# A change to a kernel

A Trainium2 kernel in raw Bass. Each change is traced through the code before it is run; then its result is given, and at the end why.

## The inputs

From the reference program:

~~~python
kernel_name = 'mk_decoder_preln_d4_seqx_r8_54ed21'
~~~

The reference program's inputs, by name, type and shape:

~~~text
x: float32 [4, 256, 256]
ctx_2048: float32 [4, 256, 256]
L0_attn_Wq: float32 [256, 512]
L0_attn_Wk: float32 [256, 256]
L0_attn_Wv: float32 [256, 256]
L0_attn_Wo: float32 [512, 256]
L0_ffn_up_kernel: float32 [256, 1024]
L0_ffn_up_bias: float32 [1024]
L0_ffn_down_kernel: float32 [1024, 256]
L0_ffn_down_bias: float32 [256]
L1_attn_ln1_g: float32 [256]
L1_attn_ln1_b: float32 [256]
L1_attn_ln2_g: float32 [256]
L1_attn_ln2_b: float32 [256]
L1_attn_tm_w: float32 [256]
L1_attn_tm_u: float32 [256]
L1_attn_tm_mu_r: float32 [256]
L1_attn_tm_mu_k: float32 [256]
L1_attn_tm_mu_v: float32 [256]
L1_attn_tm_Wr: float32 [256, 256]
L1_attn_tm_Wk: float32 [256, 256]
L1_attn_tm_Wv: float32 [256, 256]
L1_attn_tm_Wout: float32 [256, 256]
L1_attn_cm_mu_r: float32 [256]
L1_attn_cm_mu_k: float32 [256]
L1_attn_cm_Wr: float32 [256, 256]
L1_attn_cm_Wk: float32 [256, 256]
L1_attn_cm_Wv: float32 [256, 256]
L1_xattn_gamma: float32 []
L1_ffn_down_w: float32 [256, 128]
L1_ffn_down_b: float32 [128]
L1_ffn_up_w: float32 [128, 256]
L1_ffn_up_b: float32 [256]
L1_ffn_router_w: float32 [256, 8]
L1_ffn_router_b: float32 [8]
L1_ffn_shared_w1: float32 [128, 128]
L1_ffn_shared_b1: float32 [128]
L1_ffn_shared_w2: float32 [128, 128]
L1_ffn_shared_b2: float32 [128]
L1_ffn_core_w: float32 [256, 256]
L1_ffn_core_b: float32 [256]
L1_ffn_e0_w1: float32 [128, 128]
L1_ffn_e0_b1: float32 [128]
L1_ffn_e0_w2: float32 [128, 128]
L1_ffn_e0_b2: float32 [128]
L1_ffn_e1_w1: float32 [128, 256]
L1_ffn_e1_b1: float32 [256]
L1_ffn_e1_w2: float32 [256, 128]
L1_ffn_e1_b2: float32 [128]
L1_ffn_e2_w1: float32 [128, 384]
L1_ffn_e2_b1: float32 [384]
L1_ffn_e2_w2: float32 [384, 128]
L1_ffn_e2_b2: float32 [128]
L1_ffn_e3_w1: float32 [128, 512]
L1_ffn_e3_b1: float32 [512]
L1_ffn_e3_w2: float32 [512, 128]
L1_ffn_e3_b2: float32 [128]
L1_ffn_e4_w1: float32 [128, 128]
L1_ffn_e4_b1: float32 [128]
L1_ffn_e4_w2: float32 [128, 128]
L1_ffn_e4_b2: float32 [128]
L1_ffn_e5_w1: float32 [128, 256]
L1_ffn_e5_b1: float32 [256]
L1_ffn_e5_w2: float32 [256, 128]
L1_ffn_e5_b2: float32 [128]
L1_ffn_e6_w1: float32 [128, 384]
L1_ffn_e6_b1: float32 [384]
L1_ffn_e6_w2: float32 [384, 128]
L1_ffn_e6_b2: float32 [128]
L1_ffn_e7_w1: float32 [128, 512]
L1_ffn_e7_b1: float32 [512]
L1_ffn_e7_w2: float32 [512, 128]
L1_ffn_e7_b2: float32 [128]
L2_attn_wq: float32 [256, 256]
L2_attn_wk: float32 [256, 64]
L2_attn_wv: float32 [256, 64]
L2_attn_wo: float32 [256, 256]
L2_ffn_router_w: float32 [16, 256]
L2_ffn_w_gate: float32 [16, 256, 176]
L2_ffn_w_up: float32 [16, 256, 176]
L2_ffn_w_down: float32 [16, 176, 256]
L2_ffn_sh_gate: float32 [256, 704]
L2_ffn_sh_up: float32 [256, 704]
L2_ffn_sh_down: float32 [704, 256]
L2_ffn_sh_gate_w: float32 [256, 1]
L3_attn_wq: float32 [256, 256]
L3_attn_wk: float32 [256, 64]
L3_attn_wv: float32 [256, 64]
L3_attn_wo: float32 [256, 256]
L3_xattn_w: float32 [256]
L3_xattn_u: float32 [256]
L3_ffn_W_up: float32 [1024, 256]
L3_ffn_W_gate: float32 [1024, 256]
L3_ffn_W_down: float32 [256, 1024]
~~~

## The kernel

This version passes the check below. Parts that the changes do not touch are left out, as marked.

~~~python
from contextlib import ExitStack
import numpy as np
import concourse.bass as bass
from concourse import mybir
F32 = mybir.dt.float32
BF16 = mybir.dt.bfloat16
U32 = mybir.dt.uint32
ALU = mybir.AluOpType
ACT = mybir.ActivationFunctionType
AX = mybir.AxisListType.X
P = 128
B, T, D = 4, 256, 256
TT = B * T // P
KD = D // P
CH = 512
# ... lines 16 to 47 left out
    at, n = {}, 0
    for name, size in sizes.items():
        at[name] = (n, size)
# ... lines 51 to 73 left out
        at, n = C_AT[name]
# ... lines 75 to 79 left out
    for hd, paired in ((32, False), (8, True), (16, False)):
# ... lines 81 to 110 left out
def build_decoder(nc, x, ctx, wa, wb, wl, w2s, w2u, w2d, vec, rowv, const, out):
# ... lines 112 to 120 left out
    CXT = sb("CXT", [P, KD, B * T])
# ... lines 122 to 129 left out
    PS = es.enter_context(nc.psum_tensor("PS", [P, 8, 512], F32))
# ... lines 131 to 133 left out
    def part(store, at, name, k=None):
# ... lines 135 to 164 left out
    S = {n: sem(n) for n in names}
    done = dict.fromkeys(names, 0)
# ... lines 167 to 174 left out
    for name, (before, ended) in OVER.items():
        S[name] = S[before]
        done[name] = ended
    def link(eng, ins, name):
        done[name] += 1
        ins.then_inc(S[name], 1)
        eng.wait_ge(S[name], done[name])
    def loads(sp):
        half = TT // 2
        few = C_AT["cos32"][0]
        raw = sum(A_SIZES[n] for n in RAW_A)
        last = A_AT["wr"][0]
        first = A_AT["o0"][0]
        sp.dma_start(X[:, 0:half, :], tok(x)[:, 0:half, :]).then_inc(S["x_in0"], 16)
        sp.dma_start(CST[:, 0:few], const[:, 0:few]).then_inc(S["ident_in"], 16)
        sp.dma_start(X[:, half:TT, :], tok(x)[:, half:TT, :]).then_inc(S["x_in1"], 16)
# ... lines 191 to 209 left out
    def norm_steps(st, src, dst, dstT=None, first=False, rows=None, pre=None, copies=None, parts=None, tbank=None, begun=True):
        tag = str(nc.next_id())
        tmp = lambda name, shape: st.enter_context(nc.sbuf_tensor(name + tag, shape, F32))
# ... lines 213 to 237 left out
        def measure(dve, g):
# ... lines 239 to 244 left out
            for t in (2 * g, 2 * g + 1):
                dve.bn_stats(stats[:, t, :], src[:, t, :]).then_inc(S["stats"], 1)
# ... lines 247 to 249 left out
        def apply(dve, g):
# ... lines 251 to 253 left out
            for t in (2 * g, 2 * g + 1):
                dve.tensor_scalar(dst[:, t, :], src[:, t, :], mom[:, t, 0:1], rstd[:, t:t + 1],
                                  ALU.subtract, ALU.mult).then_inc(S["normed"], 1)
        def rest_of(dve, g):
            dve.wait_ge(S["part_first"], d["part_first"] + g + 1)
            dve.tensor_tensor(left(g), turned(g), split(0, g), ALU.subtract).then_inc(S["part_rest"], 1)
        def third(dve, g):
            dve.wait_ge(S["part_second"], d["part_second"] + g + 1)
            dve.tensor_tensor(split(2, g), left(g), split(1, g), ALU.subtract).then_inc(S["part_third"], 1)
# ... lines 263 to 296 left out
        def product(pe, g):
            lhs, rhs, nk = rows
            for t in (2 * g, 2 * g + 1):
                for k in range(nk):
                    last = pe.matmul(PS[:, 4 + g, t % 2 * D:(t % 2 + 1) * D], lhs(k, t), rhs(k), start=k == 0, stop=k == nk - 1)
                last.then_inc(S["o_proj"], 1)
# ... lines 303 to 314 left out
        return dict(begin=begin, root=root, copy=copy, measure=measure, apply=apply, vector=vector, scalar=scalar, tensor=tensor, product=product, turn=turn, columns=columns, tokens=tokens)
# ... lines 316 to 329 left out
    def capped_attention(QT, KT, V, wo, scale, softcap, after):
        UNITS = 4
        NQ = B * UNITS
        NPAIR = 2 * NQ
        d = dict(done)
        tag = str(nc.next_id())
        with ExitStack() as st:
            def tmp(name, shape, dt=F32):
                return st.enter_context(nc.sbuf_tensor(name + tag, shape, dt))
            PT = tmp("PT", [P, 6, 2, 512])
            RD = tmp("RD", [P, 2, T])
            RB = tmp("RB", [P, UNITS, T])
            ones8 = cst("cols8", 4)
            quad = lambda g: (g // UNITS, g % UNITS)
            scores = lambda p: PS[:, 2 * (p % 2):2 * (p % 2) + 2, 0:384]
            values = lambda g: PS[:, 4 + g % 2, 0:T]
            sums = lambda b: PS[:, 6 + b % 2, 0:T]
            outs = lambda b: PS[:, (7, 6, 6, 7)[b], :].rearrange("p (t n) -> p t n", t=2)
            with nc.Block() as block:
                @block.tensor
                def _(pe):
                    def score(p):
# ... lines 352 to 354 left out
                        for n in range(2):
                            for h in range(2):
# ... lines 357 to 359 left out
                                last = pe.matmul(scores(p)[:, h, n * T:n * T + T - n * P], k, q, start=True, stop=True,
                                                 skip_group_check=True, tile_position=(at, 0))
                        last.then_inc(S["cap_scores"], 1)
                    def product(g):
                        b, u = quad(g)
                        pe.wait_ge(S["cap_masked"], d["cap_masked"] + 2 * g + 2)
                        if g >= 2:
                            pe.wait_ge(S["cap_copied"], d["cap_copied"] + g - 1)
                        if u == 0 and b >= 2:
                            pe.wait_ge(S["cap_inv"], d["cap_inv"] + b - 1)
                        if u == 0 and b == 3:
                            pe.wait_ge(S["cap_added"], 1)
                        for what in range(2):
                            for n in range(2):
                                for s in range(4):
                                    at = 32 * s
                                    src = PT[:, (2 * g + s // 2) % 6, s % 2, n * T:n * T + T - n * P]
                                    if what == 0:
                                        lhs = V[:, 2 * b + n, (u // 2) * P + at:(u // 2) * P + at + 32]
                                        last = pe.matmul(values(g)[at:at + 32, n * P:T], lhs, src, start=n == 0, stop=n == 1,
                                                         skip_group_check=True, tile_position=(0, at))
                                    else:
                                        last = pe.matmul(sums(b)[at:at + 32, n * P:T], ones8[:, u, :], src,
                                                         start=u == 0 and n == 0, stop=u == UNITS - 1 and n == 1,
                                                         skip_group_check=True, tile_position=(0, at))
                        last.then_inc(S["cap_pv"], 1)
                    def out_product(b):
                        pe.wait_ge(S["cap_scaled"], d["cap_scaled"] + UNITS * (b + 1))
                        pe.wait_ge(S["cap_inv"], d["cap_inv"] + min(b + 2, B))
                        if b == 2:
                            pe.wait_ge(S["cap_added"], b)
                        for j in range(2):
                            t = 2 * b + j
                            for k in range(UNITS):
                                last = pe.matmul(outs(b)[:, j, :], QT[:, k, t * P:(t + 1) * P], wo[:, k, :],
                                                 start=k == 0, stop=k == UNITS - 1, skip_group_check=True)
# ... lines 396 to 398 left out
                    for g in range(NQ):
                        if g + 1 < NQ:
                            score(2 * g + 2)
                            score(2 * g + 3)
                        if g:
                            product(g - 1)
                        if g >= 10 and g % UNITS == 2:
                            out_product(g // UNITS - 2)
                    product(NQ - 1)
# ... lines 408 to 410 left out
                def _(act):
                    def tanh(p):
# ... lines 413 to 415 left out
                        act.activation(PT[:, p % 6, :, 0:384], scores(p), ACT.Tanh, scale=scale / softcap).then_inc(S["cap_tanh"], 1)
                    def exp(p):
                        act.wait_ge(S["cap_tanh"], d["cap_tanh"] + p + 1)
                        v = PT[:, p % 6, :, 0:384]
                        act.activation(v, v, ACT.Exp, scale=softcap).then_inc(S["cap_exp"], 1)
                    for g in range(NQ):
# ... lines 422 to 428 left out
                def _(pool):
                    def scaled(b):
                        for u in range(UNITS):
                            g = b * UNITS + u
# ... lines 433 to 435 left out
                            pool.tensor_tensor(o, o, RB[:, u, :], ALU.mult).then_inc(S["cap_scaled"], 1)
                    for p in range(NPAIR):
                        pool.wait_ge(S["cap_exp"], d["cap_exp"] + p + 1)
                        v = PT[:, p % 6].rearrange("p h (a n) -> p (h a) n", a=4)[:, 0:8:2, :]
# ... lines 440 to 445 left out
                def _(dve):
                    def add(b):
                        dve.wait_ge(S["cap_out"], b + 1)
                        v = X[:, 2 * b:2 * b + 2, :]
                        dve.tensor_tensor(v, outs(b), v, ALU.add).then_inc(S["cap_added"], 1)
                        if b < MEASURED:
                            dve.wait_ge(S["cap_added"], b + 1)
                            after["measure"](dve, b)
                    for g in range(NQ):
                        b, u = quad(g)
                        dve.wait_ge(S["cap_pv"], d["cap_pv"] + g + 1)
                        dve.tensor_copy(QT[:, u, b * T:(b + 1) * T], values(g)).then_inc(S["cap_copied"], 1)
                        if u == UNITS - 1:
                            dve.reciprocal(RD[:, b % 2], sums(b)).then_inc(S["cap_inv"], 1)
                            dve.wait_ge(S["cap_inv"], d["cap_inv"] + b + 1)
                            if b:
                                dve.wait_ge(S["cap_scaled"], d["cap_scaled"] + UNITS * b)
                            for v in range(UNITS):
                                dve.stream_shuffle(RB[:, v, :], RD[:, b % 2], [8 * v] * 32).then_inc(S["cap_wide"], 1)
                        if g >= 10 and g % UNITS == 2:
                            add(g // UNITS - 2)
                    add(B - 2)
                    add(B - 1)
            for name, k in (("cap_scores", NPAIR), ("cap_tanh", NPAIR), ("cap_exp", NPAIR), ("cap_masked", NPAIR),
                            ("cap_pv", NQ), ("cap_copied", NQ), ("cap_inv", B), ("cap_wide", NQ), ("cap_scaled", NQ)):
                done[name] += k
    def shifted_attention(hd, causal, scale, queries, keys, values, output, gamma=None, norm=None, ready=None, prepare=None,
# ... lines 473 to 475 left out
        UNITS = 2 * B
        NQ = UNITS * r
        W = 384 if causal else 512
        spans = [(0, T), (P if causal else 0, T)]
        d = dict(done)
        tag = str(nc.next_id())
        with ExitStack() as st:
            def tmp(name, shape, dt=F32):
                return st.enter_context(nc.sbuf_tensor(name + tag, shape, dt))
            PT = tmp("PT", [P, 3, 4, 512])
# ... lines 486 to 492 stand in the diff
                VM = tmp("VM", [P, 2, 2, r * (P + hd)])
                RI = tmp("RI", [P, 2, T])
            SIDE = 288
            TS = tmp("TS", [P, 2 * SIDE])
            IV = tmp("IV", [P, T // 32 * r])
            if causal:
# ... lines 499 to 501 left out
            ones = cst("cols32", 1)
            low, high = (cst("qm16")[:, j:j + 1] for j in range(2))
            place = lambda g: (g // r, g % r)
# ... lines 505 to 507 left out
            done["dve_chain"] += setup
            st_bank = lambda g, k: 4 + (4 * g + k) % 3
            st_slot = lambda k: (2, 3, 0, 1)[k]
            with nc.Block() as block:
# ... lines 512 to 516 left out
                def _(pe):
                    def score(g, half):
                        U, v = place(g)
                        if ready is not None and v == 0 and half == 0:
                            ready(pe, U)
                        if g:
                            if half == 0:
# ... lines 524 to 527 left out
                        steps = []
                        for m in (1, 0):
                            n = P * (m + 1) if causal else T
                            for s in slots[half]:
                                steps.append((m, s, n))
                        return U, v, steps
                    def score_step(g, U, v, m, s, n):
                        rows = slice(32 * s, 32 * s + 32)
                        return pe.matmul(PS[:, s, m * T:m * T + n], queries(U, v)[rows, m * P:(m + 1) * P],
                                         keys(U, v)[rows, 0:n], start=True, stop=True, skip_group_check=True,
                                         tile_position=(32 * s, 0))
                    def shifted_wait(g, half):
                        pair = 2 * g + half
                        if half == 0:
                            pe.wait_ge(S["at_shift"], d["at_shift"] + g + 1)
                        if pair >= 1:
                            pe.wait_ge(S["at_exp"], d["at_exp"] + 2 * pair - 1)
                    def shifted_step(g, half, n, j):
                        U, v = place(g)
                        k = 2 * half + j
                        s = st_slot(k)
                        rows = slice(32 * s, 32 * s + 32)
                        lo, hi = spans[n]
                        bank = PS[:, st_bank(g, k), n * T:n * T + hi - lo]
                        last = pe.matmul(bank, keys(U, v)[rows, n * P:(n + 1) * P], queries(U, v)[rows, lo:hi], start=n == 0,
                                         stop=r > 1, skip_group_check=True, tile_position=(32 * s, 0))
                        return last
                    def subtract_step(g, half, j):
                        k = 2 * half + j
                        s = st_slot(k)
                        rows = slice(32 * s, 32 * s + 32)
                        parts = MR[rows, g % 2].rearrange("p (a n) -> p a n", a=1).to_broadcast([32, 2, T])
                        return pe.matmul(PS[:, st_bank(g, k), :].rearrange("p (a n) -> p a n", a=2), onesb[rows], parts,
                                         start=False, stop=True, skip_group_check=True, tile_position=(32 * s, 0))
                    def both(gs, gt, half):
                        if gs is not None:
                            U, v, steps = score(gs, half)
                        if gt is not None:
                            shifted_wait(gt, half)
                        for n in range(2):
                            if gs is not None:
                                for (m, s, w) in steps[2 * n:2 * n + 2]:
                                    last_s = score_step(gs, U, v, m, s, w)
                            if gt is not None:
                                for j in range(2):
                                    last_t = shifted_step(gt, half, n, j)
                        if gt is not None and r == 1:
                            for j in range(2):
                                last_t = subtract_step(gt, half, j)
                        if gs is not None:
                            last_s.then_inc(S["at_scores"], 1)
                        if gt is not None:
                            last_t.then_inc(S["at_shifted"], 1)
# ... lines 581 to 587 stand in the diff
                            last = pe.transpose(turned[:, m * P:(m + 1) * P], MX[:, g % 2, m, :], identb[:] if r == 1 else ident)
                        last.then_inc(S["at_turned"], 1)
                    def product_both(g, n):
                        U, v = place(g)
                        h = order[v]
                        if n == 0:
                            if causal:
                                pe.wait_ge(S["at_masked"], d["at_masked"] + 2 * g + 2)
                            else:
                                pe.wait_ge(S["at_exp"], d["at_exp"] + 4 * g + 4)
                            if g == 0:
                                pe.wait_ge(S["at_blank"], d["at_blank"] + 1)
                            if v == 0:
                                pe.wait_ge(S["at_values"], d["at_values"] + 2 * U + 2)
                                if U:
                                    pe.wait_ge(S["at_copied"], d["at_copied"] + U)
                        side = h * hd // 16 * T
                        lo, hi = spans[n]
                        for s in range(4):
                            at = 32 * s
                            last = pe.matmul(PS[at:at + 32, 7, side + lo:side + hi], VM[:, U % 2, n, h * P + at:h * P + at + 32],
                                             PT[:, g % 3, s, n * T:n * T + hi - lo], start=v == 0 and n == 0,
# ... lines 610 to 632 stand in the diff
                        ahead = g + 2 if g + 2 < NQ else None
                        here = g if 0 <= g < NQ else None
                        both(ahead, here, 0)
                        if 0 <= g + 1 < NQ:
                            if g < 1:
# ... lines 638 to 647 stand in the diff
                    if after is not None:
                        for b in range(B):
                            pe.wait_ge(S["at_out"], d["at_out"] + 2 * (b + 1))
                            after["product"](pe, b)
                @block.vector
                def _(dve):
# ... lines 654 to 663 left out
                    def maxima(g, half):
                        dve.wait_ge(S["at_scores"], d["at_scores"] + 2 * g + half + 1)
                        ps = PS[:, 2 * half:2 * half + 2, :]
                        if causal:
                            for s in slots[half]:
# ... lines 669 to 673 left out
                            last.then_inc(S["at_max"], 1)
                            return
                        if r == 1:
                            mx = M4[:, g % 2].rearrange("p m s -> p s m")[:, 2 * half:2 * half + 2, :]
                        else:
                            mx = MX[:, g % 2].rearrange("p m (s c) -> p s m c", s=4)[:, 2 * half:2 * half + 2, :, spare(g)]
# ... lines 680 to 695 stand in the diff
                        if r == 1:
                            if g >= 2:
                                dve.wait_ge(S["at_shifted"], d["at_shifted"] + 2 * g - 2)
                            dve.tensor_copy(MR[:, g % 2], turned).then_inc(S["at_shift"], 1)
                        else:
                            q = queries(U, v)
                            dve.tensor_tensor(q, turned, q, ALU.add).then_inc(S["at_shift"], 1)
                    def invert(U):
                        dve.wait_ge(S["at_copied"], d["at_copied"] + U + 1)
                        iv = IV[:].rearrange("p (x o) -> p x o", o=1).to_broadcast([P, T // 32 * r, hd])
                        if r == 1:
                            o = OD[:, U % 2, T:2 * T]
                            dve.transpose(TS[:, 0:T], o).then_inc(S["at_flipped"], 1)
                            sums, inverse = TS[:, 0:T].rearrange("p (j c) -> p j c", c=32)[:, :, 0], IV[:]
                        else:
                            o = RI[:, U % 2]
                            dve.transpose(TS[:].rearrange("p (a x) -> p a x", a=2)[:, :, 0:T],
                                          OD[:, U % 2].rearrange("p (a n) -> p a n", a=2)).then_inc(S["at_flipped"], 1)
                            sums = TS[:, 16:16 + 2 * (SIDE - 16)].rearrange("p (a x) -> p a x", a=2)[:, :, 0:T].rearrange(
                                "p a (j c) -> p a j c", c=32)[:, :, :, 0:16:hd]
                            inverse = IV[:].rearrange("p (j a k) -> p a j k", a=2, k=r // 2)
                        dve.wait_ge(S["at_flipped"], d["at_flipped"] + 2 * U + 1)
                        dve.reciprocal(inverse, sums).then_inc(S["at_flipped"], 1)
                        dve.wait_ge(S["at_flipped"], d["at_flipped"] + 2 * U + 2)
                        dve.transpose(o, iv).then_inc(S["at_inv"], 1)
                    for g in range(-2, NQ + 2):
                        if 0 <= g + 1 < NQ:
# ... lines 723 to 728 stand in the diff
                                norm["apply"](dve, 2)
                            if norm is not None and g == -1:
# ... lines 731 to 737 stand in the diff
                            after["measure"](dve, b)
                @block.scalar
                def _(act):
                    def exp(g, k):
                        i = 4 * g + k
                        act.wait_ge(S["at_shifted"], d["at_shifted"] + 2 * g + k // 2 + 1)
                        if g >= 3:
                            act.wait_ge(S["at_pv"], d["at_pv"] + g - 2)
                        act.activation(PT[:, g % 3, st_slot(k), 0:W], PS[:, st_bank(g, k), 0:W], ACT.Exp, scale=scale
                                       ).then_inc(S["at_exp"], 1)
                    def copy(U):
                        act.wait_ge(S["at_pv"], d["at_pv"] + r * (U + 1))
                        if U >= 2:
                            act.wait_ge(S["at_out"], d["at_out"] + U - 1)
                        if gamma is None:
                            act.activation(OD[:, U % 2], PS[:, 7, :], ACT.Copy).then_inc(S["at_copied"], 1)
                        else:
                            act.activation(OD[:, U % 2, 0:T], PS[:, 7, 0:T], ACT.Copy, scale=gamma)
                            act.activation(OD[:, U % 2, T:2 * T], PS[:, 7, T:2 * T], ACT.Copy).then_inc(S["at_copied"], 1)
                    if norm is not None:
                        norm["scalar"](act, MEASURED)
                    for g in range(NQ + 1):
                        if g < NQ:
# ... lines 761 to 768 left out
                def _(pool):
                    def stage_values(U):
                        if U >= 2:
                            pool.wait_ge(S["at_pv"], d["at_pv"] + r * (U - 1))
                        for n in range(2):
                            pool.tensor_copy(
                                VM[:, U % 2, n].rearrange("p (h x) -> p h x", h=r)[:, :, 0:P].rearrange(
                                    "p h (s c) -> p h s c", s=4)[:, :, :, 0:hd],
                                values(U, n).rearrange("p (s h c) -> p h s c", s=4, h=r)).then_inc(S["at_values"], 1)
                    def blank():
# ... lines 779 to 783 left out
                                pool.memset(mine.rearrange("p w (x c) -> p w x c", c=16)[:, :, :, empty:empty + hd], 0.0)
                            at = h * hd ^ 16
                            last = pool.memset(mine.rearrange("p w (s c) -> p w s c", c=32)[:, :, :, at:at + hd], 1.0)
                        last.then_inc(S["at_blank"], 1)
                    def mask(g, half):
                        pool.wait_ge(S["at_exp"], d["at_exp"] + 4 * g + 2 * half + 2)
                        s = st_slot(2 * half)
# ... lines 791 to 796 stand in the diff
                        pool.tensor_scalar(a, a, low, None, ALU.mult).then_inc(S["at_sided"], 1)
                        pool.tensor_scalar(b, b, high, None, ALU.mult).then_inc(S["at_sided"], 1)
                        pool.wait_ge(S["at_sided"], d["at_sided"] + 3 * U + 2)
                        pool.tensor_tensor(a, a, b, ALU.add).then_inc(S["at_sided"], 1)
                    def scaled(U):
                        pool.wait_ge(S["at_inv"], d["at_inv"] + U + 1)
                        dst, add = output(U)
# ... lines 804 to 816 left out
                        prepare(pool)
                    if r > 1:
                        stage_values(0)
                        stage_values(1)
                    for g in range(NQ + 3):
                        if r > 1 and g >= 2 and (g - 2) % r == r - 1 and (g - 2) // r + 2 < UNITS:
                            stage_values((g - 2) // r + 2)
# ... lines 824 to 829 stand in the diff
                            scaled((g - 3) // r)
            for name, k in (("at_scores", 2 * NQ), ("at_max", 2 * NQ), ("at_turned", NQ), ("at_shift", NQ),
# ... lines 832 to 840 stand in the diff
        nchunk = CH // T
        CTX = TT // 2
        BUF = 4
        work = [(w["q"], QT, j, c) for j in range(nq) for c in range(NCH)]
        work += [(w["k"], KT, j, c) for j in range(2) for c in range(NCH)]
        NW = len(work)
        with ExitStack() as st:
            tag = str(nc.next_id())
            def tmp(name, shape, dt=F32):
                return st.enter_context(nc.sbuf_tensor(name + tag, shape, dt))
            RC, RS = tmp("RC", [P, BUF, CH]), tmp("RS", [P, BUF, CH])
            norm = norm_steps(st, X, H, to_HT, first=True, tbank=lambda g: 4 + g)
            d = dict(done)
# ... lines 854 to 870 left out
            with nc.Block() as block:
# ... lines 872 to 875 left out
                def _(pe):
                    norm["tensor"](pe)
                    pe.wait_ge(*arrived)
                    for n, (a, _, j, c) in enumerate(work):
# ... lines 880 to 923 left out
                def _(pool):
                    pool.wait_ge(S["const_in"], 16)
                    for n, (_, dst, j, c) in enumerate(work):
# ... lines 927 to 952 left out
        done["turned"] += CTX
        for name, k in (("proj", NW), ("rope_pair", NW), ("rope_cos", NW), ("rope_sin", NW), ("rope_sum", NW), ("v_proj", TT), ("v_out", TT)):
            done[name] += k
    def project_paired(w, hd, V, spread, arrived=None, **norm_of):
# ... lines 957 to 962 left out
        with ExitStack() as st:
            tag = str(nc.next_id())
            norm = norm_steps(st, X, H, to_HT, tbank=lambda g: 4 + g, **norm_of)
            d = dict(done)
            RC, RS, ROT = (st.enter_context(nc.sbuf_tensor(x + tag, [P, 2, CH], F32)) for x in ("RC", "RS", "ROT"))
            with nc.Block() as block:
                @block.tensor
                def _(pe):
# ... lines 971 to 977 left out
                    for n, (a, _, j, c) in enumerate(work):
# ... lines 979 to 1023 left out
                def _(act):
                    norm["scalar"](act)
                    for n, (_, query, j, c) in enumerate(work):
# ... lines 1027 to 1030 left out
        for name, k in (("proj", NW), ("rope_pair", NW), ("rope_cos", NW), ("rope_sin", NW), ("rope_sum", NW), ("spread", NW),
                        ("v_proj", TT), ("v_out", TT)):
            done[name] += k
    def masked_heads(act, dst, src, hd, blk):
        for v in range(32 // hd):
            ins = act.activation(dst[:, v][blk], src, ACT.Copy, scale=cst(f"qm{hd}")[:, v:v + 1])
        return ins
    def spared_keys(act, dst, src, blk):
        for c in range(2):
            ins = act.activation(dst[:, c][blk], src, ACT.Identity, bias=cst("kb")[:, c:c + 1], scale=cst("km")[:, c:c + 1])
        return ins
    def grouped_attention(layer, w, hd, scale, arrived=None, turned=False, copies=None, **norm_of):
# ... lines 1043 to 1046 left out
        with ExitStack() as s2:
            V = H
# ... lines 1049 to 1057 left out
            shifted_attention(hd, True, scale,
                              queries=lambda U, v: QM[:, v, U % 2, span(U)],
                              keys=lambda U, v: KS[:, v % 2, U % 2, span(U)],
                              values=lambda U, n: V[:, U // 2 * 2 + n, U % 2 * P:(U % 2 + 1) * P],
                              output=lambda U: (QT[:, U % 2, span(U)], False), after=later)
        return st, later
    def self_attention(layer, w, nq, hd, scale, softcap, arrived, beside):
# ... lines 1065 to 1067 left out
        V = st.enter_context(nc.sbuf_tensor(f"V{layer}", [P, TT, D], F32))
# ... lines 1069 to 1072 left out
    def cross_attention(hd, gamma=None, norm=None, loads=None):
        shifted_attention(hd, False, float(hd) ** -0.5,
                          queries=lambda U, v: H[:, U, :], keys=lambda U, v: CX[:, U, :],
                          values=lambda U, n: CXT[:, n, U * P:(U + 1) * P],
# ... lines 1077 to 1080 left out
    def quantise_fp4():
# ... lines 1082 to 1085 left out
        NG = CH // 32
# ... lines 1087 to 1091 left out
        at = {}
        rounded = lambda m: piece(order[m]).bitcast(BF16)[:, 0:CH]
        upper = lambda m: piece(order[m]).bitcast(BF16).rearrange("p (n h) -> p n h", h=2)[:, :, 1]
        def begin(tmp):
            at.update(sizes=H[:].rearrange("p t d -> p (t d)").bitcast(BF16).rearrange("p (m n) -> p m n", m=early), signed=tmp("SP", [P, 2, CH]),
                      steps=tmp("IND", [P, 2, 7, CH], BF16), small=tmp("SM", [P, 3, early * NG]))
# ... lines 1098 to 1126 left out
        def steps_of(dve, m):
# ... lines 1128 to 1130 left out
            for j, (middle, rise) in enumerate(STEPS):
                dve.tensor_scalar(at["steps"][:, m % 2, j, :], at["sizes"][:, m], middle, rise, ALU.is_ge, ALU.mult).then_inc(S["q_steps"], 1)
# ... lines 1133 to 1146 left out
        def turned_over(pe, i, bank):
# ... lines 1148 to 1153 left out
            for j in range(4):
# ... lines 1155 to 1160 left out
                last = pe.matmul(PS[:, bank, j * P:(j + 1) * P], rounded(m)[:, at0:at0 + P], identb[:], start=True, stop=True,
                                 skip_group_check=True)
            last.then_inc(S["q_turned"], 1)
        def copied(act, i, bank):
            g = TURNS[i]
            act.wait_ge(S["q_turned"], i + 1)
            if g < 4:
                dst, src = up0[:, g // 2, 4 * (g % 2) * P:(4 * (g % 2) + 4) * P], PS[:, bank, :]
            else:
                dst, src = dn0[:, 2 * (g - 4):2 * (g - 4) + 2, :], PS[:, bank, :].rearrange("p (f n) -> p f n", f=2)
            act.activation(dst, src, ACT.Copy).then_inc(S["q_copied"], 1)
# ... lines 1172 to 1189 left out
        return dict(begin=begin, tensor=beside_tensor, vector=beside_vector, scalar=beside_scalar, turn=turned_over, copy=copied)
    spare_row = ROW[:, R_AT["b_dn0"][0]:R_AT["b_dn0"][0] + R_AT["b_dn0"][1]]
    gelu_b1, bias_column = spare_row[:, 0:sum(FB1)], spare_row[:, sum(FB1):sum(FB1) + 1]
    def mlp(n, up, down, bias, **norm_of):
        tag = str(nc.next_id())
        with ExitStack() as st:
            def tmp(name, shape, dt=F32):
                return st.enter_context(nc.sbuf_tensor(name + tag, shape, dt))
# ... lines 1198 to 1202 left out
            with nc.Block() as block:
                @block.tensor
                def _(pe):
# ... lines 1206 to 1215 left out
                    def go_down(i, c):
                        pe.wait_ge(S["pr_third"], d["pr_third"] + NCH * i + c + 1)
                        for q in range(TPC):
                            t = c * TPC + q
                            for j in range(3):
                                last = pe.matmul(PS[:, 4 + t // 2, (t % 2) * D:(t % 2 + 1) * D], AP_[:, j, c, q * P:(q + 1) * P],
                                                 down(i), start=i == 0 and t % 2 == 0 and j == 0, stop=i == n - 1 and j == 2,
                                                 skip_group_check=True)
# ... lines 1224 to 1236 left out
                def _(dve):
                    norm["vector"](dve)
                    for m in range(NCH * n):
                        a = AO[:, m % NCH]
                        dve.wait_ge(S["pr_first"], d["pr_first"] + m + 1)
                        dve.tensor_tensor(a, a, AP_[:, 0, m % NCH], ALU.subtract).then_inc(S["pr_rest"], 1)
                        dve.wait_ge(S["pr_second"], d["pr_second"] + m + 1)
                        dve.tensor_tensor(AP_[:, 2, m % NCH], a, AP_[:, 1, m % NCH], ALU.subtract).then_inc(S["pr_third"], 1)
# ... lines 1245 to 1277 left out
    def mixing():
# ... lines 1279 to 1281 left out
        with ExitStack() as st:
            def tmp(name, shape, dt=F32):
                return st.enter_context(nc.sbuf_tensor(name + tag, shape, dt))
# ... lines 1285 to 1302 left out
            with nc.Block() as block:
                @block.vector
                def _(dve):
                    def measure(which, g, src):
                        for t in (2 * g, 2 * g + 1):
                            dve.bn_stats(stats[:, which, t, :], src(t)).then_inc(S["stats"], 1)
# ... lines 1309 to 1316 left out
                    def norm_twice(g):
# ... lines 1318 to 1320 left out
                        for t in (2 * g, 2 * g + 1):
                            dve.tensor_scalar(N[:, t, :], X[:, t, :], mom[:, 0, t, 0:1], rstd[:, 1, t:t + 1],
                                              ALU.subtract, ALU.mult).then_inc(S["mx_normed"], 1)
                        for t in (2 * g, 2 * g + 1):
                            dve.tensor_scalar(H[:, t, :], X[:, t, :], mom[:, 0, t, 0:1], rstd[:, 0, t:t + 1],
                                              ALU.subtract, ALU.mult).then_inc(S["mx_based"], 1)
                    def mix(g, mus, first):
                        dve.wait_ge(S["mx_padded"], KD * (first[1] + g + 1))
                        prev = AP_[:, :, g, 0:T]
                        dve.tensor_tensor(DF[:, :, g, :], AP_[:, :, g, 1:T + 1], prev, ALU.subtract).then_inc(S["mx_diff"], 1)
# ... lines 1331 to 1345 left out
                    def norm_out(g):
# ... lines 1347 to 1349 left out
                        for t in (2 * g, 2 * g + 1):
                            dve.tensor_scalar(N[:, t, :], H[:, t, :], mom[:, 1, t, 0:1], rstd[:, 2, t:t + 1],
                                              ALU.subtract, ALU.mult).then_inc(S["mx_normed"], 1)
# ... lines 1353 to 1359 left out
                    def norm_last(g):
# ... lines 1361 to 1363 left out
                        for t in (2 * g, 2 * g + 1):
                            dve.tensor_scalar(H[:, t, :], X[:, t, :], mom[:, 2, t, 0:1], rstd[:, 3, t:t + 1],
                                              ALU.subtract, ALU.mult).then_inc(S["mx_based"], 1)
# ... lines 1367 to 1393 left out
                def _(pe):
# ... lines 1395 to 1401 left out
                    def product(g, n, w, bank):
                        for j in range(KD):
                            for k in range(KD):
                                last = pe.matmul(PS[:, bank, j * T:(j + 1) * T], w[:, k, j * P:(j + 1) * P], XM[:, n, k, g, :],
                                                 start=k == 0, stop=k == KD - 1)
                        return last
# ... lines 1408 to 1411 left out
                    def products(g):
                        for n, (w, bank, name) in enumerate((("wr", bank_r, "mx_r"), ("wk", bank_k, "mx_k"), ("wv", bank_v, "mx_v"))):
# ... lines 1414 to 1420 left out
                            product(g, n, wA(w, KD), bank(g)).then_inc(S[name], 1)
# ... lines 1422 to 1441 left out
                    def key_products(g):
# ... lines 1443 to 1447 left out
                        product(g, 0, wA("ck", KD), bank_v(g)).then_inc(S["mx_ck"], 1)
# ... lines 1449 to 1547 left out
    def experts1():
# ... lines 1549 to 1555 left out
        with ExitStack() as st:
            def tmp(name, shape, dt=F32):
                return st.enter_context(nc.sbuf_tensor(name + tag, shape, dt))
# ... lines 1559 to 1572 left out
            with nc.Block() as block:
# ... lines 1574 to 1667 left out
                def _(dve):
# ... lines 1669 to 1681 left out
                    dve.tensor_tensor(PRB[:], LG[:], wide(r1), ALU.subtract).then_inc(S["dve_mark"], 1)
# ... lines 1683 to 1687 left out
                    dve.tensor_tensor(LG[:], PRB[:], wide(r2), ALU.subtract).then_inc(S["dve_mark"], 1)
# ... lines 1689 to 1733 left out
    def experts2(sums, over_partitions, scales, replace):
# ... lines 1735 to 1739 left out
        for name, before in reused.items():
            S[name] = S[before]
            done[name] = done[before]
        with ExitStack() as st:
            def tmp(name, shape, dt=F32):
                return st.enter_context(nc.sbuf_tensor(name + tag, shape, dt))
# ... lines 1746 to 1753 left out
            lower, ones = tmp("lowerb", [P, P], BF16), tmp("onesb", [P, P], BF16)
# ... lines 1755 to 1790 left out
            with nc.Block() as block:
# ... lines 1792 to 1819 left out
                def _(pe):
# ... lines 1821 to 1837 left out
                    def go_down(i, c):
# ... lines 1839 to 1841 left out
                        for j in range(TPC):
                            t = c * TPC + j
                            last = pe.matmul(PS[:, 4 + t // 2, (t % 2) * D:(t % 2 + 1) * D], MO[:, c, j * P:(j + 1) * P],
                                             chunk(i, 2), start=i in (0, FRONT) and t % 2 == 0, stop=i in (FRONT - 1, NSH - 1),
                                             skip_group_check=True)
# ... lines 1847 to 1853 left out
                    def count(pe):
# ... lines 1855 to 1858 left out
                        for t in range(1, TT):
                            pe.matmul(PS[:, 7, t * E2:n], ones[:], m[:, 0:(TT - t) * E2], start=False, stop=t == TT - 1,
                                      skip_group_check=True)
                        for t in range(TT):
                            last = pe.matmul(PS[:, 7, n:n + E2], ones[:], m[:, t * E2:(t + 1) * E2], start=False, stop=t == TT - 1,
                                             skip_group_check=True)
# ... lines 1865 to 2017 left out
                def _(dve):
# ... lines 2019 to 2039 left out
                    def residents(half):
# ... lines 2041 to 2043 left out
                        dve.tensor_tensor(INR[:, half * n:(half + 1) * n, :], own, every, ALU.is_equal).then_inc(S["built"], 1)
                    dve.tensor_scalar(lower[:], cst("tril"), -1.0, 1.0, ALU.mult, ALU.add)
                    dve.tensor_copy(ones[:], cst("ones"))
# ... lines 2047 to 2053 left out
                    dve.tensor_tensor(PRB, LB, wide(r1), ALU.subtract).then_inc(S["dve_mark"], 1)
# ... lines 2055 to 2179 left out
    def wkv_scan(left, norm):
        tag = str(nc.next_id())
        with ExitStack() as st:
            def tmp(name, shape, dt=F32):
                return st.enter_context(nc.sbuf_tensor(name + tag, shape, dt))
# ... lines 2185 to 2190 left out
            V = CXT[:].rearrange("p k (b t) -> p k b t", t=T)
# ... lines 2192 to 2195 left out
            with nc.Block() as block:
                @block.vector
                def _(dve):
                    def gaps(b):
# ... lines 2200 to 2204 left out
                        dve.tensor_tensor(EV[:, :, b, :], K[:, :, b, :], old(O, b), ALU.subtract).then_inc(S["gaps"], 1)
# ... lines 2206 to 2304 left out
                def _(pe):
# ... lines 2306 to 2320 left out
                    def turn(b):
                        for j in range(2):
                            pe.matmul(PS[:, 4 + b, j * D:(j + 1) * D], ident, X[:, 2 * b + j, :], start=j == 0, stop=False,
                                      skip_group_check=True)
# ... lines 2325 to 2338 left out
    def ternary():
        mats = [wL(x) for x in ("up3", "gate3", "dn3")]
        NPC = 2048 // CH
        at = L_N + RING2 * 3 * D
# ... lines 2343 to 2354 left out
        def over_partitions(pe, at):
            pe.wait_ge(S["abs_sums"], len(pieces))
            pe.matmul(at[:, 0:len(pieces)], cst("ones"), rs[:], start=False, stop=True, skip_group_check=True).then_inc(S["abs_total"], 1)
# ... lines 2358 to 2371 left out
    def ternary_mlp(exact, SC, parts):
# ... lines 2373 to 2375 left out
        with ExitStack() as st:
            def tmp(name, shape, dt=F32):
                return st.enter_context(nc.sbuf_tensor(name, shape, dt))
# ... lines 2379 to 2382 left out
            with nc.Block() as block:
                @block.tensor
                def _(pe):
# ... lines 2386 to 2397 left out
                    def go_down(i, c):
                        pe.wait_ge(S["pr_third"], d["pr_third"] + NCH * i + c + 1)
                        for q in range(TPC):
                            t = c * TPC + q
                            for j in range(3):
                                last = pe.matmul(PS[:, 4 + t // 2, (t % 2) * D:(t % 2 + 1) * D], MP[:, j, c, q * P:(q + 1) * P],
                                                 down[:, i, :], start=i == 0 and t % 2 == 0 and j == 0, stop=i == n - 1 and j == 2,
                                                 skip_group_check=True)
# ... lines 2406 to 2442 left out
                def _(dve):
# ... lines 2444 to 2451 left out
                    def rest_of(i, c):
                        dve.wait_ge(S["pr_first"], d["pr_first"] + NCH * i + c + 1)
                        dve.tensor_tensor(MO[:, c], MO[:, c], MP[:, 0, c], ALU.subtract).then_inc(S["pr_rest"], 1)
                    def third(i, c):
                        dve.wait_ge(S["pr_second"], d["pr_second"] + NCH * i + c + 1)
                        dve.tensor_tensor(MP[:, 2, c], MO[:, c], MP[:, 1, c], ALU.subtract).then_inc(S["pr_third"], 1)
# ... lines 2458 to 2478 left out
    def cross16(copied):
# ... lines 2480 to 2495 left out
        with ExitStack() as cs:
            QM, KS = (cs.enter_context(nc.sbuf_tensor(x, [P, 2, TT, D], F32)) for x in ("QMX", "KSX"))
            stores.update(queries=QM, keys=KS)
            shifted_attention(hd, False, float(hd) ** -0.5,
                              queries=lambda U, v: QM[:, v, U, :], keys=lambda U, v: KS[:, v, U, :],
                              values=lambda U, n: CXT[:, n, U * P:(U + 1) * P],
# ... lines 2502 to 2586 left out
~~~

## The check

Each version is built for the chip and then run in the instruction-level simulator with its race detector on. The run must end, and the outputs must be finite and agree with the reference within bounds. A version can fail by a data race, a semaphore race, a deadlock, NaN or inf, wrong values, a read of memory that it has not written, or a refusal by the build. The simulator fills memory that was never written with NaN and refuses most reads of bytes that still belong to an earlier tile.

## Change 1, to the kernel above

~~~diff
--- before.py
+++ after.py
@@ -486,7 +486,13 @@
             MX = tmp("MX", [P, 2, 2, P], BF16 if r == 1 else F32)
             OD = tmp("OD", [P, 2, 2 * T])
             if r == 1:
-                M4, R4, S4 = (tmp(x, [P, 2, 2, 4]) for x in ("MA", "MB", "MC"))
+                M4, R4 = (tmp(x, [P, 2, 2, 4]) for x in ("MA", "MB"))
+                PAIRED = tmp("PAIRED", [P, 4, T])
+                for name, before in (("at_paired", "cap_inv"), ("at_sums", "cap_added")):
+                    if name not in S:
+                        S[name] = S[before]
+                        done[name] = done[before]
+                d = dict(done)
                 MR = tmp("MR", [P, 2, T], BF16)
                 onesb = tmp("onesb", [P, P], BF16)
             else:
@@ -581,7 +587,7 @@
                     idle = lambda g: 7 if norm is None or g >= 0 else 4
                     def turn(g):
                         if r == 1:
-                            pe.wait_ge(S["at_parts"], d["at_parts"] + 5 * g + 5)
+                            pe.wait_ge(S["at_parts"], d["at_parts"] + 4 * g + 4)
                         else:
                             pe.wait_ge(S["at_max"], d["at_max"] + 2 * g + 2)
                         for m in range(2):
@@ -610,23 +616,22 @@
                                              stop=v >= r - 2 and n == 1, skip_group_check=True, tile_position=(0, at))
                         if n:
                             last.then_inc(S["at_pv"], 1)
-                    def product(g, what):
-                        U, v = place(g)
-                        if what == 0:
-                            pe.wait_ge(S["at_exp"], d["at_exp"] + 4 * g + 4)
-                            if v == 0 and U:
-                                pe.wait_ge(S["at_copied"], d["at_copied"] + U)
+                    def product_sums(g):
+                        pe.wait_ge(S["at_paired"], d["at_paired"] + 2 * g + 2)
+                        if g:
+                            pe.wait_ge(S["at_copied"], d["at_copied"] + g)
+                        for s in range(4):
+                            at = 32 * s
+                            last = pe.matmul(PS[at:at + 32, 7, T:2 * T], ones[:, 0, :], PAIRED[:, s, :], start=True, stop=True,
+                                             skip_group_check=True, tile_position=(0, at))
+                        last.then_inc(S["at_sums"], 1)
+                    def product_values(g):
                         for n in range(2):
-                            lo, hi = spans[n]
                             for s in range(4):
                                 at = 32 * s
-                                src = PT[:, g % 3, s, n * T:n * T + hi - lo]
-                                lhs = ones[:, 0, :] if what else values(U, n)[:, at:at + 32]
-                                last = pe.matmul(PS[at:at + 32, 7, what * T + lo:what * T + hi], lhs, src,
-                                                 start=what == 0 and v == 0 and n == 0, stop=v == r - 1 and n == 1,
-                                                 skip_group_check=True, tile_position=(0, at))
-                        if what:
-                            last.then_inc(S["at_pv"], 1)
+                                last = pe.matmul(PS[at:at + 32, 7, 0:T], values(g, n)[:, at:at + 32], PT[:, g % 3, s, n * T:(n + 1) * T],
+                                                 start=False, stop=n == 1, skip_group_check=True, tile_position=(0, at))
+                        last.then_inc(S["at_pv"], 1)
                     if norm is not None:
                         warm(pe, 0, 24)
                     for g in range(-2, NQ + 1):
@@ -638,10 +643,16 @@
                                 warm(pe, idle(g), 4)
                             turn(g + 1)
                         if g >= 1:
-                            (product if r == 1 else product_both)(g - 1, 0)
+                            if r == 1:
+                                product_sums(g - 1)
+                            else:
+                                product_both(g - 1, 0)
                         both(ahead, here, 1)
                         if g >= 1:
-                            (product if r == 1 else product_both)(g - 1, 1)
+                            if r == 1:
+                                product_values(g - 1)
+                            else:
+                                product_both(g - 1, 1)
                         else:
                             warm(pe, idle(g), 8 if g < -1 else 4)
                     warm(pe, 0, 20 if after is None else 4)
@@ -680,16 +691,14 @@
                         dve.tensor_reduce(mx, ps.rearrange("p s (m n) -> p s m n", m=2), AX, ALU.max).then_inc(S["at_max"], 1)
                     def parts(g):
                         col = lambda c: MX[:, g % 2].rearrange("p m (s c) -> p m s c", s=4)[:, :, :, c]
-                        steps = [lambda: dve.tensor_scalar(col(0), M4[:, g % 2], -1.0, None, ALU.mult),
-                                 lambda: dve.tensor_tensor(R4[:, g % 2], M4[:, g % 2], col(0), ALU.add),
-                                 lambda: dve.tensor_scalar(col(1), R4[:, g % 2], -1.0, None, ALU.mult),
-                                 lambda: dve.tensor_tensor(S4[:, g % 2], R4[:, g % 2], col(1), ALU.add),
-                                 lambda: dve.tensor_scalar(col(2), S4[:, g % 2], -1.0, None, ALU.mult)]
                         dve.wait_ge(S["at_max"], d["at_max"] + 2 * g + 2)
-                        for n, step in enumerate(steps):
-                            if n:
-                                dve.wait_ge(S["at_parts"], d["at_parts"] + 5 * g + n)
-                            step().then_inc(S["at_parts"], 1)
+                        m, rest = M4[:, g % 2], R4[:, g % 2]
+                        dve.tensor_scalar(col(0), m, -1.0, None, ALU.mult).then_inc(S["at_parts"], 1)
+                        dve.wait_ge(S["at_parts"], d["at_parts"] + 4 * g + 1)
+                        dve.tensor_tensor(rest, m, col(0), ALU.add).then_inc(S["at_parts"], 1)
+                        dve.scalar_tensor_tensor(col(1), m, -1.0, col(0), ALU.mult, ALU.subtract).then_inc(S["at_parts"], 1)
+                        dve.wait_ge(S["at_parts"], d["at_parts"] + 4 * g + 3)
+                        dve.scalar_tensor_tensor(col(2), rest, -1.0, col(1), ALU.mult, ALU.subtract).then_inc(S["at_parts"], 1)
                     def shift(g):
                         U, v = place(g)
                         dve.wait_ge(S["at_turned"], d["at_turned"] + g + 1)
@@ -723,6 +732,8 @@
                             shift(g + 1)
                         if g + 2 < NQ:
                             maxima(g + 2, 0)
+                            if r == 1 and g >= 2:
+                                invert(g - 2)
                             maxima(g + 2, 1)
                             if norm is not None and g == -2:
                                 norm["measure"](dve, 3)
@@ -731,7 +742,7 @@
                                 norm["apply"](dve, 3)
                             if r == 1:
                                 parts(g + 2)
-                        if g >= 2 and (g - 2) % r == r - 1:
+                        if g >= 2 and (g - 2) % r == r - 1 and (r > 1 or g + 2 >= NQ):
                             invert((g - 2) // r)
                     if after is not None:
                         for b in range(MEASURED):
@@ -791,6 +802,14 @@
                         v = PT[:, g % 3, s:s + 2].rearrange("p s (a n) -> p (s a) n", n=P)[:, 0:8:2, :]
                         pool.affine_select(v, v, [[0, 4], [1, P]], ALU.is_ge, 0.0, base=0,
                                            channel_multiplier=-1).then_inc(S["at_masked"], 1)
+                    def paired(g):
+                        for half in range(2):
+                            pool.wait_ge(S["at_exp"], d["at_exp"] + 4 * g + 2 * half + 2)
+                            if half == 0 and g:
+                                pool.wait_ge(S["at_sums"], d["at_sums"] + g)
+                            s = st_slot(2 * half)
+                            pool.tensor_tensor(PAIRED[:, s:s + 2, :], PT[:, g % 3, s:s + 2, 0:T], PT[:, g % 3, s:s + 2, T:2 * T],
+                                               ALU.add).then_inc(S["at_paired"], 1)
                     def joined(U):
                         pool.wait_ge(S["at_flipped"], d["at_flipped"] + 2 * U + 1)
                         a, b = OD[:, U % 2, 0:T], OD[:, U % 2, T:2 * T]
@@ -824,6 +843,8 @@
                         if g < NQ and causal:
                             mask(g, 0)
                             mask(g, 1)
+                        if g < NQ and r == 1:
+                            paired(g)
                         if r > 1 and g >= 2 and (g - 2) % r == r - 1:
                             joined((g - 2) // r)
                         if g >= 3 and (g - 3) % r == r - 1:
@@ -832,9 +853,12 @@
                             ("at_shifted", 2 * NQ), ("at_exp", 4 * NQ), ("at_masked", 2 * NQ if causal else 0),
                             ("at_values", 2 * UNITS if r > 1 else 0), ("at_pv", NQ), ("at_copied", UNITS), ("at_inv", UNITS),
                             ("at_out", UNITS), ("at_added", 0 if output(0)[1] is False else UNITS),
-                            ("at_parts", 5 * NQ if r == 1 else 0), ("at_flipped", 2 * UNITS), ("at_blank", 1 if r > 1 else 0),
+                            ("at_parts", 4 * NQ if r == 1 else 0), ("at_flipped", 2 * UNITS), ("at_blank", 1 if r > 1 else 0),
                             ("at_sided", 3 * UNITS if r > 1 else 0)):
                 done[name] += k
+            if r == 1:
+                done["at_paired"] += 2 * NQ
+                done["at_sums"] += NQ
     def project(w, nq, hd, QT, KT, V, kernels, arrived, first):
         cos = cst(f"cos{hd}", 1)
         sin = cst(f"sin{hd}", 1)
~~~

### Trace

1. The diff, in order.
 - Setup, r == 1: `S4` goes. `PAIRED` [P, 4, T] F32 arrives (4 KiB per partition). `at_paired` takes the semaphore of `cap_inv`, `at_sums` that of `cap_added`, with bases copied from `done`. `d` is copied again.
 - `turn`: waits for 4 `at_parts` per g instead of 5.
 - `product` is replaced by `product_sums` (bank 7, columns T:2T) and `product_values` (bank 7, columns 0:T).
 - The PE loop calls sums, then `both`, then values.
 - `parts`: four VectorE instructions instead of five.
 - DVE loop: `invert(g - 2)` moves between the two `maxima` when g + 2 < NQ. The tail condition changes to match.
 - Pool: new `paired(g)`, called before `scaled(g - 3)`.
 - Totals: `at_parts` 4 * NQ, `at_paired` 2 * NQ, `at_sums` NQ.

2. Does `parts` still give a three-way split of -m? col0 = bf16(-m) and rest = m + col0. The third instruction gives (-m) - col0 = -rest, rounded into col1. The fourth gives -rest - col1, rounded into col2. The old chain gives the same terms. The wait for 4g+1 covers col0. The wait for 4g+3 covers rest and col1. The g = 0 increments end at 4, and `turn(0)` waits for 4; g = 7 ends at 32 and waits for 32. The scalar is an immediate and every input is in SBUF. Nothing is wrong here.

3. Does `start=False` on every values matmul leave stale sums? With r = 1, UNITS = NQ = 8. `product_sums(0)` writes each quadrant of bank 7 with `start=True`. By the Trainium skill's PSUM page, that clears the written bits over the whole 2 KiB bank in that quadrant, then sets those of columns T:2T. `both(..., 1)` writes score banks 2 and 3 and shifted banks among 4 to 6. `product_values(0)` therefore finds columns 0:T clear, so n=0 overwrites and n=1 adds. Warm matmuls on bank 7 are issued at g < 1, before the first sums. The accumulation closes.

4. Is bank 7 protected from the ScalarE copy? `product_sums(g)` waits for `at_copied` base + g: 1 at g=1, 4 at g=4, 7 at g=7. Values follow it on the PE. `copy(U)` waits for `at_pv` U + 1, incremented by the last values matmul. The TensorE page states that matmuls finish in program order, so the sums are complete too.

5. Who orders PT? `paired(g)` waits for exp counts 4g+2 and 4g+4, then adds the two 256-column halves. `product_sums(g)` waits for 2g+2 pair increments, so `product_values(g)` inherits the exps. `exp(g, k)` for g >= 3 waits for `at_pv` g-2, which follows product g-3 and its pair adds. At g=3, slot 0 is reused after `at_pv` 1. PT is covered. The Pool operands are all SBUF F32 of shape [P, 2, 256], with no PSUM operand.

6. Does the moved `invert` close a cycle? At DVE trip 2, `shift(3)`, `maxima(4, 0)`, then `invert(0)` wait for copy 1. That copy needs values(0), issued in PE trip 1, which needs parts(2) and shift(1), both from earlier DVE trips. At trip 5, `invert(3)` runs inside the block; at trips 6 to 9 the tail condition runs inverts 4 to 7. All eight occur once.

7. Could Pool and ScalarE block each other? `copy(U)` for U=2 waits for `at_out` 1, made by `scaled(0)` in Pool trip 3, behind `paired(3)`, which waits for all four exps of g=3. If `copy(2)` precedes exp(3, 3) on ScalarE, a cycle exists; if it follows them, none does. The ScalarE loop body is among the left-out lines, so this stays undecided.

8. PAIRED has one buffer. Is its reuse ordered? The intended guard is `pool.wait_ge(S["at_sums"], d["at_sums"] + g)`, with the increment on the last matmul of `product_sums(g - 1)`. Its base is `done["cap_added"]`, while the semaphore is physically that of `cap_added`.
 - `capped_attention` increments it in `add(b)`: `dve.tensor_tensor(v, outs(b), v, ALU.add).then_inc(S["cap_added"], 1)`. `add` is called for b = 0, 1 in the loop (g = 10 and 14), then `add(B - 2)` and `add(B - 1)`: four increments.
 - Its waits are absolute: `pe.wait_ge(S["cap_added"], 1)`, `pe.wait_ge(S["cap_added"], b)` and `dve.wait_ge(S["cap_added"], b + 1)`. So the semaphore starts at 0 there and ends at 4.
 - The closing tuple lists cap_scores, cap_tanh, cap_exp, cap_masked, cap_pv, cap_copied, cap_inv, cap_wide and cap_scaled. `cap_added` is absent, so `done["cap_added"]` stays 0 on the printed lines. For `cap_inv` the tuple adds B = 4, so `at_paired` gets the correct base.

9. Does the capped layer run before the r == 1 attention? Its projection uses `first=True`, which puts it at the first layer; the call order itself is left out. With that order, the semaphore holds 4 while `d["at_sums"]` is 0.
 - g=1: wait for 1, value already 4: it passes with no sums done.
 - g=4: wait for 4, passes likewise.
 - g=7: wait for 7, met after three sums, though seven are needed.

10. Does anything else order `paired(1)` after `product_sums(0)`? Half 0 waits for exp count 6, meaning exp(1, 1). That needs shifted(1) half 0, issued at PE trip 1 in `both(3, 1, 0)`, ahead of `product_sums(0)` in the same trip. `scaled` begins only at Pool trip 3. So Pool may write PAIRED[:, 2:4] while `product_sums(0)` still reads it, and no other wait intervenes. Half 1 waits for exp(1, 3), whose shifted matmuls come after the sums on the PE, so it is ordered; half 0 is not.

11. Other bases: `done["at_paired"] += 2 * NQ` and `done["at_sums"] += NQ` match the increments, and the `if name not in S` guard keeps a second call consistent. A wrong first base would persist through it.

12. Weighing: the split, the PSUM bits, PT reuse and the invert schedule hold. The ScalarE/Pool cycle rests on unseen lines. The stale base of `at_sums` follows from the printed tuple, unless a left-out line raises `done["cap_added"]`. It leaves the single PAIRED buffer overwritten with no order against the sums matmuls. The expected first failure is a data race on PAIRED between the Pool add and the PE read.

Verdict before the run: it fails with a data race (chance of passing: 27 in 100).

### Result

The version failed with a data race.

~~~text
RaceCondition: Single-core race (core 0)
WRITE(PAIRED1658) without proper synchronization with prior op READ(PAIRED1658) which is PE instruction #679, but this WRITE is only synchronized with PE instructions through #674.
Prior Instruction I-1783 :  PE Matmult out=[dt.float32@PS_set+265984:[[4096, 32], [1, 256]]] in=[dt.float32@PAIRED1658_set+512:[[1024, 128], [1, 256]], dt.float32@CST_set+2461:[[2685, 128], [1, 32]]] start_tensor_calc=True stop_tensor_calc=True tile_size=(128, 32) tile_position=(0, 64) 
Current Instruction I-2384 :  PL TensorTensor wait:S[cap_added]>=1 out=[dt.float32@PAIRED1658_set+512:[[1024, 128], [1, 512]]] in=[dt.float32@PT1658_set+3072:[[6144, 128], [512, 2], [1, 256]], dt.float32@PT1658_set+3328:[[6144, 128], [512, 2], [1, 256]]] op=AluOpType.add  update:S[cap_inv]++1
~~~

## Trying a fix

Steps 8 to 10 found it: the Pool add on PAIRED, slot 2, g=1, waits for S[cap_added]>=1, so the base is 0, and PE #679 in `product_sums(0)` is unordered. `at_sums` must start at 4; the closing tuple should count `cap_added`, as it counts `cap_inv`.

~~~diff
--- before.py
+++ after.py
@@ -468,5 +468,6 @@
                     add(B - 1)
             for name, k in (("cap_scores", NPAIR), ("cap_tanh", NPAIR), ("cap_exp", NPAIR), ("cap_masked", NPAIR),
-                            ("cap_pv", NQ), ("cap_copied", NQ), ("cap_inv", B), ("cap_wide", NQ), ("cap_scaled", NQ)):
+                            ("cap_pv", NQ), ("cap_copied", NQ), ("cap_inv", B), ("cap_wide", NQ), ("cap_scaled", NQ),
+                            ("cap_added", B)):
                 done[name] += k
     def shifted_attention(hd, causal, scale, queries, keys, values, output, gamma=None, norm=None, ready=None, prepare=None,
~~~

With base 4, `paired(g)` waits for 4 + g, met only after `product_sums(g - 1)`, so the single buffer is safe at every g. The sums of g - 1 need only earlier pair adds and copies, so this wait adds no cycle on the printed lines. The risks are the unseen ScalarE order of `copy` and `exp` from step 7, and a left-out name sharing `cap_added` or `cap_inv`. They look smaller than the cured fault. Chance of passing: 77 in 100.

The patched version passed the check.

The run confirms that base 4 removes the reported race and that no deadlock follows in the simulator; the patched version was not run on a chip. The patch cures the fault and gives up no part of the change. Adding B to the base where `at_sums` borrows `cap_added` would give the same base by the printed lines; that version was not run. The forecast's "need only earlier pair adds and copies" is too narrow: `turn(g + 1)` also precedes the sums on the PE.

## Why change 1 failed

The rule comes from the code: `wait_ge` compares a running total, so a borrowed semaphore needs a base equal to its real count. Before the change there was no PAIRED: the sums read PT, whose slots `exp` reuses behind `at_pv`.

The same race is open on a chip. The Trainium skill's architecture overview says the engines run in parallel and meet only through semaphores, so Pool can overwrite PAIRED under the matmul. Wrong sums there are an inference.

The trace in hindsight. The forecast before the first run was right, and steps 8 to 10 decided it. Step 9 inferred the layer order from `first=True`, with the calls left out; both runs are consistent with it. Step 7 left a ScalarE and Pool cycle open on left-out lines; the patched version keeps that schedule and ran to its end, so no such deadlock occurs in the simulator.

To carry over. When a new semaphore name borrows an old semaphore together with its `done` entry, count the old name's increments and check that the base which the new name takes equals that number; absolute waits such as `S["cap_added"], b + 1` hint that the `done` entry may not have been advanced.
